# A change to a kernel

A Trainium2 kernel in raw Bass. Each change is traced through the code before it is run; then its result is given, and at the end why.

## The inputs

From the reference program:

~~~python
kernel_name = 'mk_flamingo_gated_d1_seqx_r4_26d503'
~~~

The reference program's inputs, by name, type and shape:

~~~text
x: float32 [4, 512, 512]
ctx_1024: float32 [4, 512, 256]
g_xattn: float32 [1]
g_ffn: float32 [1]
L0_xattn_in_proj_w: float32 [512, 256]
L0_xattn_conv_w: float32 [512, 4]
L0_xattn_conv_b: float32 [512]
L0_xattn_x_proj_w: float32 [48, 512]
L0_xattn_dt_proj_w: float32 [512, 16]
L0_xattn_dt_proj_b: float32 [512]
L0_xattn_A_log: float32 [512, 16]
L0_xattn_D: float32 [512]
L0_ffn_gate_weight: float32 [64, 512]
L0_ffn_inv_mapping: int32 [8, 8]
L0_ffn_mask_up_W: float32 [8, 512, 8]
L0_ffn_gate_W: float32 [8, 352, 512]
L0_ffn_gate_qa: float32 [8, 8, 8, 512]
L0_ffn_gate_qb: float32 [8, 8, 352, 8]
L0_ffn_gate_scale: float32 [8, 352]
L0_ffn_up_W: float32 [8, 352, 512]
L0_ffn_up_qa: float32 [8, 8, 8, 512]
L0_ffn_up_qb: float32 [8, 8, 352, 8]
L0_ffn_up_scale: float32 [8, 352]
L0_ffn_down_W: float32 [8, 512, 352]
L0_ffn_down_qa: float32 [8, 8, 8, 352]
L0_ffn_down_qb: float32 [8, 8, 512, 8]
L0_ffn_down_scale: float32 [8, 512]
L0_ffn_sh_gate_W: float32 [704, 512]
L0_ffn_sh_up_W: float32 [704, 512]
L0_ffn_sh_down_W: float32 [512, 704]
~~~

## The kernel

This version passes the check below. Parts that the changes do not touch are left out, as marked.

~~~python
from contextlib import ExitStack
import concourse.bass as bass
from concourse import mybir
F32 = mybir.dt.float32
F32R = mybir.dt.float32r
I32 = mybir.dt.int32
ALU = mybir.AluOpType
ACT = mybir.ActivationFunctionType
AX_X = mybir.AxisListType.X
P = 128
B, L, H = 4, 512, 512
HC = H // P
LC = L // P
DM = 256
NS, DR, TAPS = 16, 16, 4
NF, NK, NR = 8, 8, 8
# ... lines 17 to 19 left out
I = 352
# ... lines 21 to 28 left out
PRE_IN, PRE_XP, PRE_DT, PRE_ALL = 0, 2 * H, 3 * H, 4 * H
# ... lines 30 to 32 left out
C_ID, C_MA, C_MB, C_E, C_AL, C_CW, C_CB, C_DB, C_D, C_GW, C_GX, C_GF, C_IO, C_ALL = (
    0, 128, 129, 130, 162, 226, 242, 246, 250, 254, 510, 511, 512, 513)
def gated_ssm_moe(nc, x, ctxT, gu, dd, pre, rr, cst, inv, out):
    with ExitStack() as ctx:
        def sb(name, shape, dt=F32):
            return ctx.enter_context(nc.sbuf_tensor(name, shape, dt))
# ... lines 39 to 42 left out
        NB = NX * B
# ... lines 44 to 57 left out
        tile_of = {"gm0": gm[0], "gm1": gm[1], "gm2": gm[2], "dw": dwt, "dq": dqt, "qa": qat, "qb": qbn}
        width = {"gm0": PW[0], "gm1": PW[1], "gm2": PW[2], "dw": RAW, "dq": Q_D, "qa": HC * P, "qb": I}
        raw = [sb("raw%d" % k, [P, RAW]) for k in range(2)]
        with nc.sbuf_tensor("pr", [P, 2, PRE_ALL], F32R) as pr:
            pass
        raw += [sb("raw%d" % k, [P, RAW]) for k in (2, 3)]
        sb("pr_rest", [P, 2 * PRE_ALL - 2 * RAW])
        scr = {k: dram("scr_" + k, [NX if k[0] == "g" or k == "dw" else NF, P, 2 * width[k]]) for k in tile_of}
        scr_pr = dram("scr_pr", [P, 2 * PRE_ALL])
        scr_gq = dram("scr_gq", [NF, P, GQ])
        w_d = dram("w_d", [B, NE, L])
        ws_d = dram("ws_d", [NE, NR, L])
        bc_d = dram("bc_d", [B, NS, 2, L])
        cs = sb("cs", [P, C_GW + 3])
        pm = sb("pm", [NE, NE])
        a_neg = cs[:, C_AL:C_AL + HC * NS]
        cwh, cbh = sb("cwh", [P, HC * TAPS]), sb("cbh", [P, HC])
        gwx = sb("gwx", [P, HC, 3 * NE], F32R)
        sel2 = sb("sel2", [P, NE])
# ... lines 77 to 82 stand in the diff
        aw, dawf = sb("aw", [P, L]), sb("dawf", [P, L])
        inv_f = dawf[0:NE, 0:NE]
        awt, aw_h = sb("awt", [P, 4, L], F32R), sb("aw_h", [P, L], F32R)
        a_g, a_u, aw_g, aw_u = awt[:, 0], awt[:, 1], awt[:, 2], awt[:, 3]
        wsm = sb("wsm", [P, L], F32R)
        daw_s = sb("daw_s", [P, L], F32R)
        tt = sb("tt", [P, 2, L])
        muT = tt[:].rearrange("p a l -> p (a l)")[:, 0:HC * 3 * HALF].rearrange("p (c n) -> p c n", c=HC)
        hhl = sb("hhl", [P, 2, IC, L], F32R)
        hh, hl = hhl[:, 0], hhl[:, 1]
        delta, du = sb("delta", [P, HC, L]), sb("du", [P, HC, L])[:]
        yx = sb("yx", [P, HC, L + TAPS - 1])
# ... lines 95 to 103 stand in the diff
        sc = sb("sc", [P, LC, NE + 2])
        m8 = sb("m8", [P, LC, 8])
# ... lines 106 to 110 left out
        flat = ring[:, 2, 0:LC * NE].rearrange("p (g k) -> p g k", k=NK)
        fz = ring[:, 2, LC * NE:2 * LC * NE].rearrange("p (g k) -> p g k", k=NK)
        soft2 = wr[:, 1].rearrange("p (c a n) -> p c a n", c=LC, a=2)
        wdT = ring[0:NE, 2]
        wT = aw[0:NE, :]
        ss = wsm[:]
        ctx_raw = ring[:, 0:2]
        hold = [dqt[:].rearrange("p a n -> p (a n)")[:, m * L:(m + 1) * L] for m in range(HC - 1)]
        hold.append(qbx[:].rearrange("p a n -> p (a n)")[:, 0:L])
        ctx_h, ctx_l = hold[0:2], hold[2:4]
        u_h, u_l = [a_g, a_u, daw_s[:], aw_g], hold
        s_r, s_st = ring[:, 3].bitcast(F32R), a_g
        gw = ring[:, 3, 0:HC * NE].rearrange("p (c n) -> p c n", c=HC)
        inv_i = ring[0:NE, 3, HC * NE:HC * NE + NE].bitcast(I32)
# ... lines 125 to 131 left out
        xflat = xx[1][:].rearrange("p c l -> p (c l)")
        pre_raw = rep.rearrange("p n a l -> p (n a l)")[:, 0:PRE_ALL]
        rflat, gflat = rep.rearrange("p n a l -> p (n a l)"), ring.rearrange("p n l -> p (n l)")
        raw_0 = [
            ("gm0", 1, rflat[:, 0:1024], -1, -1, -1, -1), ("gm1", 1, rflat[:, 1024:2048], -1, -1, -1, -1),
            ("gm2", 1, rflat[:, 2048:2816], -1, -1, -1, -1), ("dw", 1, gflat[:, 0:1536], -1, -1, -1, -1),
            ("gm0", 2, xflat[:, 0:1024], -1, -1, 5, 6), ("gm1", 2, xflat[:, 1024:2048], -1, -1, 9, 10),
            ("gm2", 2, xflat[:, 0:768], 4, -1, 13, 14), ("qa", 2, xflat[:, 1536:2048], 5, -1, 16, 17),
# ... lines 140 to 146 stand in the diff
        b_q, b_g0, b_u0, b_g1, b_u1, b_d, b_a0, b_a1 = [bank("b_" + n) for n in
                                                        ("q", "g0", "u0", "g1", "u1", "d", "a0", "a1")]
        bg, bu = [b_g0, b_g1, b_g0], [b_u0, b_u1, b_u0]
        ba = [b_a0, b_a1]
        four = [b_g0, b_u0, b_g1, b_u1]
        b_yt = [b_a0, b_a1, b_d, b_q]
        ident = cs[:, C_ID:C_ID + P]
# ... lines 154 to 167 left out
        act_s0, pool_s0, pool_sc0, dma_pst, dma_prl = (
            sem(n) for n in ("act_s0", "pool_s0", "pool_sc0", "dma_pst", "dma_prl"))
        dma_rep = [sem("dma_rep%d" % k) for k in range(NREP)]
        dma_t = {k: sem("dma_" + k) for k in tile_of}
        dma_st = {k: sem("st_" + k) for k in tile_of}
        set_dve, set_act, act_gw = (sem(n) for n in ("set_dve", "set_act", "act_gw"))
# ... lines 174 to 183 left out
        act_da, pool_dbu, dve_scan, dve_p, pool_y, pe_ys = (
            sem(n) for n in ("act_da", "pool_dbu", "dve_scan", "dve_p", "pool_y", "pe_ys"))
# ... lines 186 to 188 left out
        dve_u, act_u, pool_ul, pe_xd, act_sr, act_bc, dve_s, pe_dt, act_abs, act_relu = (
            sem(n) for n in ("dve_u", "act_u", "pool_ul", "pe_xd", "act_sr", "act_bc", "dve_s", "pe_dt", "act_abs",
                             "act_relu"))
        dve_ul, dve_relu, dve_nx = (sem(n) for n in ("dve_ul", "dve_relu", "dve_nx"))
# ... lines 193 to 202 left out
        def need(eng, s_, v):
            if v > 0:
                eng.wait_ge(s_, v)
        def dt_bank(nb, m):
            return four[m] if nb == 0 else ba[(m + 1) % 2]
# ... lines 208 to 226 left out
        piece, slot_of, use_of, before = {}, [], [], []
# ... lines 228 to 256 left out
        def ready(eng, kind, s):
            if from_scratch(s):
                eng.wait_ge(dma_t[kind], loaded(kind, s))
            elif s == 0:
                eng.wait_ge(pool_s0, place_0[kind, 0] + 1)
            else:
                eng.wait_ge(lo_done[slot_of[piece[kind, s]]], use_of[piece[kind, s]])
# ... lines 264 to 277 left out
        def _(sp):
# ... lines 279 to 287 left out
            def raw_load(k):
                kind, s = in_order[k]
                if before[k] >= 0:
                    sp.wait_ge(lo_done[slot_of[k]], use_of[k] - 1)
                elif slot_of[k] < 2:
                    sp.wait_ge(pe_gp, 2 * NF)
                else:
                    sp.wait_ge(pe_dt, 2 * HC)
                    sp.wait_ge(dma_pst, 16)
                src = raw_of(kind, w_index(s))
                dst = raw[slot_of[k]]
                if kind[0] == "g":
                    dst = dst[:, 0:width[kind]].rearrange("p (a i) -> p a i", a=2 * HC)
                elif kind == "dq":
                    dst = dst[:, 0:D_ALL - D_QA]
                elif kind == "qb":
                    dst = dst[:, 0:2 * I]
                else:
                    dst = dst[:, 0:width[kind]]
                sp.dma_start(dst, src).then_inc(dma_raw[slot_of[k]], 16)
            def raw_load_0(n):
# ... lines 309 to 317 left out
                elif n > 5:
                    sp.wait_ge(pool_s0, gone + 1)
# ... lines 320 to 343 left out
            def store_0(n):
                sp.wait_ge(pool_s0, n + 1)
# ... lines 346 to 368 left out
            def stage(e, j):
                need(sp, pe_gp, 2 * (e - 1) + j + 1)
                sp.dma_start(raw[j][:, 0:HC * I], gu[e][:, j * HC * I:(j + 1) * HC * I]).then_inc(dma_stg[j], 16)
            def stage_mu(e):
                need(sp, pe_mu, e)
                sp.dma_start(stg_mu, rr[e][:, R_MU:R_MU + H]).then_inc(dma_mu, 16)
            def stage_qa(e):
                need(sp, pe_gq, e)
# ... lines 377 to 380 left out
            def gqa_load(s):
                r = rho(s)
                need(sp, pe_qa, r)
# ... lines 384 to 392 left out
            def w_load(s):
                r, b, e = rho(s), s // NX, s % NX - 2
                k = r % 2
                need(sp, dve_dawf, r - 1)
                need(sp, pe_qa, r)
                sp.wait_ge(dma_wst, 64 * (b + 1))
                src = w_d[b][e * NK:(e + 1) * NK, :].unsqueeze(1).broadcast_to([NK, NR, L])
# ... lines 400 to 420 left out
            def load_x(nb):
                if nb > 0:
                    sp.wait_ge(act_d_u, HC * (nb + 1))
                    sp.wait_ge(dve_du, 2 * (nb + 1))
# ... lines 425 to 431 stand in the diff
            def store_out(b):
                for k, tc in enumerate(DONE):
                    sp.wait_ge(dve_dn, LC * (NX * (b + 1) - 1) + k + 1)
                    sp.dma_start(out[b][tc * P:(tc + 1) * P, :], xx[b % 2][:, tc, :]).then_inc(dma_out, 16)
            sp.dma_start(cs[:, 0:C_GW], cst[:, 0:C_GW]).then_inc(dma_cst, 16)
            sp.dma_start(cs[:, C_GW:C_GW + 3], cst[:, C_GX:C_ALL]).then_inc(dma_cst, 16)
            sp.dma_start(gw, cst[:, C_GW:C_GX].rearrange("p (c n) -> p c n", c=HC)).then_inc(dma_cst, 16)
# ... lines 439 to 441 left out
            load_x(0)
            stage_mu(0)
            stage(0, 0)
            stage(0, 1)
# ... lines 446 to 449 left out
            sp.dma_start(ws_d[:, 3:NR, :], ss[0:NE].bitcast(F32).unsqueeze(1).broadcast_to([NE, NR - 3, L])
# ... lines 451 to 453 left out
            for e in range(1, NF):
                stage_mu(e)
                stage(e, 0)
# ... lines 457 to 466 stand in the diff
                if e == 5:
                    raw_load_0(10)
                    raw_load_0(11)
                    store_0(9)
                if e == 7:
# ... lines 472 to 481 stand in the diff
                    raw_load_0(8)
                    store_0(6)
                    store_0(7)
                elif e == 6:
# ... lines 486 to 490 left out
            sp.dma_start(scr_pr, pr[:].bitcast(F32).rearrange("p a n -> p (a n)")).then_inc(dma_pst, 16)
# ... lines 492 to 496 left out
                    stores[0] += 1
            def next_pieces(s, kinds):
# ... lines 499 to 505 stand in the diff
            for s in range(NB):
                b, i = divmod(s, NX)
                if i == 0 and b > 0:
                    store_out(b - 1)
                if s > 0:
                    next_pieces(s, ("dw",))
                if i > 2:
                    next_pieces(s, ("dq",))
                if s == NX - 1:
                    stores_to(len(in_order) - 1)
# ... lines 516 to 527 stand in the diff
                    w_store(b)
                    if b < B - 1:
                        sp.wait_ge(pe_xd, b + 2)
                    w_load(s + 1)
                    aw_load(s + 1)
                    next_pieces(s + 1, ("gm2",))
# ... lines 534 to 539 stand in the diff
                    next_pieces(s + 1, ("qa", "gm0", "gm1", "gm2"))
# ... lines 541 to 546 stand in the diff
                        load_ctx(b + 2)
            store_out(B - 1)
            sp.wait_ge(dma_out, 16 * LC * B)
        @block.tensor
        def _(pe):
            mm = nc.tensor.matmul
            def in_proj(nb, ms):
# ... lines 554 to 556 left out
                for m in ms:
# ... lines 558 to 560 left out
                    for c in range(DM // P):
                        o = PRE_IN + c * H + m * P
                        for w, v in three(pr[:, 0, o:o + P], pr[:, 1, o:o + P], ctx_h[c], ctx_l[c]):
                            i = mm(ba[m % 2][:], w, v, start=(n == 0), stop=(n == 5))
                            n += 1
                    i.then_inc(pe_in, 1)
            def x_proj(nb):
# ... lines 568 to 577 stand in the diff
                        n += 1
                i.then_inc(pe_xd, 1)
            def dt_proj(nb, ms):
                pe.wait_ge(dve_s, nb + 1)
                for m in ms:
                    if m == 1:
                        pe.wait_ge(act_bc, nb + 1)
                    if m >= 2 and nb > 0:
# ... lines 586 to 592 stand in the diff
                    pe.wait_ge(dve_y3, HC * nb + dc + 1)
                    for lc in range(LC):
                        i = nc.tensor.transpose(b_yt[lc][:, dc * P:(dc + 1) * P], du[:, dc, lc * P:(lc + 1) * P], ident)
                        if dc == HC - 1:
                            i.then_inc(pe_yt, 1)
            def xn_transposed_0():
                for k, tc in enumerate((0, 2, 1, 3)):
                    pe.wait_ge(dve_nx if tc >= 2 else act_nx, tc % 2 + 1)
                    for hc in range(HC):
                        i = nc.tensor.transpose(b_yt[hc][:, tc * P:(tc + 1) * P],
                                                delta[:, tc, hc * P:(hc + 1) * P], ident)
                        if k == LC - 1:
                            i.then_inc(pe_xnT, 1)
            def xn_transposed(nb, hcs):
                pe.wait_ge(act_nx, LC * nb + 2)
                for hc in hcs:
                    if hc >= 2:
                        pe.wait_ge(dve_xnl, HC * nb + hc - 1)
                    for tc in range(LC):
                        i = nc.tensor.transpose(ba[hc % 2][:, tc * P:(tc + 1) * P],
                                                delta[:, tc, hc * P:(hc + 1) * P], ident)
                    i.then_inc(pe_xnT, 1)
            def logits_T(b):
                if b > 0:
                    pe.wait_ge(dve_dn, LC * NX * b)
                else:
                    pe.wait_ge(act_gw, 3)
                n = 0
                for c in range(HC):
                    for w, v in ((gwx[:, c, 0:2 * NE], xn_h[:, c]), (gwx[:, c, NE:3 * NE], xn_l[:, c])):
                        i = mm(b_q[:], w, v, start=(n == 0), stop=(n == 2 * HC - 1))
                        n += 1
                i.then_inc(pe_lgT, 1)
            def logits(b):
                pe.wait_ge(act_lgT, b + 1)
                for tc in range(LC):
                    i = mm(b_q[:, tc * NE:(tc + 1) * NE], lgT[:, tc * P:(tc + 1) * P], sel2[:], start=True, stop=True)
                i.then_inc(pe_lg, 1)
            def weights_transposed(b):
                pe.wait_ge(dve_rt, ROUTE_STEPS * (b + 1))
                for tc in range(LC):
                    i = mm(b_q[0:NE, tc * P:(tc + 1) * P], wd[:, tc, :], ident, start=True, stop=True)
                i.then_inc(pe_wdT, 1)
            def places(b):
                pe.wait_ge(act_wdT, b + 1)
                for tc in range(LC):
                    i = mm(b_q[:, tc * NE:(tc + 1) * NE], wdT[:, tc * P:(tc + 1) * P], pm[:], start=True, stop=True)
                i.then_inc(pe_fl, 1)
            def soft_transposed(b):
                pe.wait_ge(dve_ft, FLAT_STEPS * (b + 1))
                for tc in range(LC):
                    i = nc.tensor.transpose(b_q[:, tc * P:(tc + 1) * P],
                                            soft2[:, tc, :, :].rearrange("p a k -> p (a k)"), ident)
                i.then_inc(pe_sT, 1)
            def mask_T(e):
                pe.wait_ge(dma_mu, 16 * (e + 1))
                need(pe, dve_gq, e)
                for c in range(HC):
                    i = nc.tensor.transpose(b_d[:, c * P:(c + 1) * P], stg_mu[:, c * P:(c + 1) * P], ident)
                i.then_inc(pe_mu, 1)
            def mask_products(e, k):
                if k == 0:
                    pe.wait_ge(act_mu, e + 1)
                if k == 4:
                    pe.wait_ge(dma_mq, 16 * (e + 1))
                    for c in range(HC):
                        i = mm(b_d[:, I:GQ], muT[:, c, 0:P], stg_qa[:, c * P:(c + 1) * P],
                               start=(c == 0), stop=(c == HC - 1), skip_group_check=True)
                    i.then_inc(pe_gq, 1)
                    return
                j = k // 2
                pe.wait_ge(dma_stg[j], 16 * (e + 1))
                for c in (2 * (k % 2), 2 * (k % 2) + 1):
                    cols = slice(0, P) if j == 0 else slice(HALF, 3 * HALF)
                    i = mm(b_d[:, 0:I], muT[:, c, cols], raw[j][:, c * I:(c + 1) * I],
                           start=(j == 0 and c == 0), stop=(j == 1 and c == HC - 1), skip_group_check=True)
                if k % 2:
                    i.then_inc(pe_gp, 1)
# ... lines 671 to 727 left out
            def qa_mask(s):
# ... lines 729 to 731 left out
                mm(b_q[:], gqa[:], wsm[:], start=False, stop=True).then_inc(pe_qa, 1)
# ... lines 733 to 772 left out
            def adapter_b(s, tc):
                t = slice(tc * P, (tc + 1) * P)
                mm(down_bank(s, tc)[:], daw_s[:, t], dqt[:, 0, QA:Q_D], start=False, stop=True).then_inc(pe_dn, 1)
# ... lines 776 to 867 left out
                    down(s, tc, (2,))
                    adapter_b(s, tc)
# ... lines 870 to 893 stand in the diff
            for b in range(B):
                more = b < B - 1
# ... lines 896 to 900 left out
        def _(act):
            def f(out_, in_, func, **k):
                return nc.scalar.activation(out_, in_, func, **k)
            def rounded(out_, in_):
                return f(out_, in_, ACT.Copy)
            def hi(kind, s):
                k = piece[kind, s]
# ... lines 908 to 911 left out
                need(act, dma_st[kind], stored(kind) * stored_before(kind, s))
                rounded(tile_of[kind][:, 0], raw[slot_of[k]][:, 0:width[kind]]).then_inc(act_hi[slot_of[k]], 1)
            def hi_0(n):
# ... lines 915 to 918 left out
                if n >= 4 and (kind[0] == "g" or kind == "dw"):
                    act.wait_ge(dma_st[kind], stored(kind) * (1 if s == 2 else 2))
                rounded(tile_of[kind][:, 0], src[:, 0:width[kind]]).then_inc(act_s0, 1)
            def exp_tile(nb, T):
                t = 64 * nb + T
                need(act, dve_scan, t - 1)
# ... lines 925 to 928 left out
            def rep_load(nb, n):
                N = NS * nb + n
                need(act, pool_dbu, 4 * (N - NREP + 1))
                need(act, act_c, N - NREP + 1)
                if N < NREP:
                    act.wait_ge(pool_s0, 3)
                act.wait_ge(dma_bc, 32 * (nb + 1))
                act.dma_start(rep[:, N % NREP], bc_d[nb][n].partition_broadcast(P)).then_inc(dma_rep[N % NREP], 16)
            def c_copy(nb, n):
                N = NS * nb + n
                act.wait_ge(dma_rep[N % NREP], 16 * (N // NREP + 1))
                need(act, dve_p, 4 * N)
                if n == 0 and nb > 0:
                    act.wait_ge(dve_dn, LC * (NX * (nb - 1) + 2))
                f(c_bank(nb)[:], rep[:, N % NREP, 1], ACT.Copy).then_inc(act_c, 1)
# ... lines 944 to 951 left out
            def round_ctx(nb):
                act.wait_ge(dma_ctx, 16 * (nb + 1))
                if nb > 0:
                    need(act, pe_dn, LC * NX * (nb - 1))
# ... lines 956 to 959 left out
            def in_evac(nb, ms):
                need(act, dve_y3, HC * nb)
# ... lines 962 to 966 left out
            def conv_tanh(nb, ms):
                act.wait_ge(pe_in, HC * (nb + 1))
                for m in ms:
                    act.wait_ge(dve_cv, 12 * nb + 6 * (m // 2) + 4 + m % 2 + 1)
                    f(du[:, m, :], delta[:, m, :], ACT.Tanh).then_inc(act_tc, 1)
            def u_hi(nb, ms):
                for m in ms:
                    act.wait_ge(dve_u, HC * nb + m + 1)
# ... lines 975 to 980 stand in the diff
                for k in range(2):
                    act.dma_start(bc_d[nb][:, k, :], bcs[DR + k * NS:DR + (k + 1) * NS, :]).then_inc(dma_bc, 16)
            def dt_evac(nb, ms):
                for m in ms:
                    act.wait_ge(pe_dt, HC * nb + m + 1)
                    bias = cs[:, C_DB + m:C_DB + m + 1]
                    f(du[:, m, :], dt_bank(nb, m)[:], ACT.Abs, bias=bias).then_inc(act_abs, 1)
                    if nb > 0:
                        f(delta[:, m, :], dt_bank(nb, m)[:], ACT.Relu, bias=bias).then_inc(act_relu, 1)
            def exp_abs(nb):
                for q in range(2):
                    act.wait_ge(act_abs, HC * nb + 2 * (q + 1))
                    f(du[:, half[q], :], du[:, half[q], :], ACT.Exp, scale=-1.0).then_inc(act_ev, 1)
            def log_w(nb):
                for q in range(2):
                    act.wait_ge(dve_w, 8 * nb + q + 1)
                    f(y[:, half[q], :], w_e[q], ACT.Ln).then_inc(act_ln, 1)
            def d_u(nb, ms):
                for m in ms:
                    act.wait_ge(dve_w, 8 * nb + 5 + m // 2 if nb > 0 else 4 + 3 * (m // 2))
                    f(y[:, m, :], u_of(nb)[:, m, :], ACT.Copy, scale=cs[:, C_D + m:C_D + m + 1]).then_inc(act_d_u, 1)
            def root(u):
                act.wait_ge(dve_st, STAT_STEPS * u + 5)
                f(st[:, 1, :], st[:, 0, :], ACT.Sqrt).then_inc(act_sqrt, 1)
# ... lines 1005 to 1010 left out
            def tanh_z(nb, c):
                act.wait_ge(act_zn, LC * nb + c + 1)
                act.wait_ge(dma_bc, 32 * (nb + 1))
                need(act, dve_z, LC * nb + c)
                need(act, dve_daw, NF * (nb - 1) + (4 if c < 2 else 5))
                f(zt[:], z[:, c], ACT.Tanh).then_inc(act_tz, 1)
# ... lines 1017 to 1021 left out
            def xn_hi(nb, hcs):
                need(act, pe_gu, IC * NX * nb)
# ... lines 1024 to 1044 left out
            def mu_copy(e):
                act.wait_ge(pe_mu, e + 1)
                need(act, pe_gq, e)
                f(muT[:, :, HALF:P].rearrange("p c (k r) -> p c k r", r=NR)[:, :, :, 0:3],
                  b_d[:].rearrange("p (c a r) -> p c a r", c=HC, r=NR)[:, :, 0:NK, 0:3], ACT.Copy).then_inc(act_mu, 1)
            def gq_round(e):
                act.wait_ge(pe_gq, e + 1)
                need(act, dma_gqs, 16 * (e - 1))
                rounded(gq_st[e % 2], b_d[:, 0:GQ]).then_inc(act_gq, 1)
            def tanh(s, m):
# ... lines 1055 to 1057 left out
                f(tt[0:w, m % 2, :], bg[m][0:w, :], ACT.Tanh, scale=0.5).then_inc(act_tanh, 1)
# ... lines 1059 to 1069 left out
            def place_hi(s):
                if s >= NX:
                    act.wait_ge(pe_gu, IC * s)
                    act.wait_ge(act_aw, rho(s) + 1)
                    for rows, g_ in ((slice(0, HALF), 0), (slice(HALF, P), 1)):
                        act.dma_start(awt[rows, g_:4:2].bitcast(F32),
                                      aw_h[rows].bitcast(F32).unsqueeze(1).broadcast_to([HALF, 2, L])).then_inc(dma_awt, 16)
# ... lines 1077 to 1133 left out
            def routed(b, e):
# ... lines 1135 to 1142 left out
                if split_here:
                    hi("dw", s)
# ... lines 1145 to 1149 left out
                if more and e == 0:
                    log_w(nb)
# ... lines 1152 to 1156 left out
                if more and e == 3:
                    root(2 * nb)
# ... lines 1159 to 1176 left out
                if more and e == NF - 1:
                    root(2 * nb + 1)
# ... lines 1179 to 1199 left out
            f(a_neg, cs[:, C_AL:C_AL + HC * NS], ACT.Exp).then_inc(set_act, 1)
            f(tgx[:], cs[:, C_GW:C_GW + 1], ACT.Tanh).then_inc(set_act, 1)
            round_ctx(0)
            act.wait_ge(dma_pre, 16)
            rounded(pr[:, 0, 0:PRE_XP], pre_raw[:, 0:PRE_XP]).then_inc(act_pre, 1)
            rounded(pr[:, 0, PRE_XP:PRE_ALL], pre_raw[:, PRE_XP:PRE_ALL]).then_inc(act_pre, 1)
            act.wait_ge(set_dve, SETUP_DVE)
# ... lines 1207 to 1243 stand in the diff
                if T in (8, 12, 16, 20):
                    tanh_z(0, (T - 8) // 4)
            root(1)
            norm_x1(0, (0, 1))
            xn_hi(0, range(HC))
            for b in range(B):
                shared_0(b, b < B - 1)
                shared_1(b, b < B - 1)
# ... lines 1252 to 1254 left out
        def _(pool):
# ... lines 1256 to 1258 left out
            def lo_piece(kind, s):
                k = piece[kind, s]
# ... lines 1261 to 1265 left out
            def lo_0(n, part):
# ... lines 1267 to 1272 left out
                if part == parts_0(n) - 1:
                    i.then_inc(pool_s0, 1)
            def scale_0(n):
# ... lines 1276 to 1279 left out
                v.tensor_tensor(q, q, s_, ALU.mult).then_inc(pool_sc0, 1)
            def scale(kind, s):
                k = piece[kind, s]
# ... lines 1283 to 1285 left out
                v.tensor_tensor(q, q, s_, ALU.mult).then_inc(pool_scale, 1)
# ... lines 1287 to 1290 left out
            def u_lo(nb, ms):
                for m in ms:
                    pool.wait_ge(act_u, HC * nb + m + 1)
                    lo(u_l[m], u_of(nb)[:, m, :], u_h[m]).then_inc(pool_ul, 1)
            def dbu(nb, T):
                t, N = 64 * nb + T, NS * nb + T // 4
                if T == 0 or T == 2:
                    pool.wait_ge(dve_du, 2 * nb + T // 2 + 1)
# ... lines 1299 to 1308 stand in the diff
                pool.wait_ge(dve_p, 64 * nb + T + 1)
                if T >= 4:
                    pool.wait_ge(pool_y, 64 * (nb - 1) + T - 3)
                yd = y[:, T % 4, :]
                v.tensor_tensor(yd, yd, ring[:, T % NRING], ALU.add).then_inc(pool_y, 1)
            ctx_lo(0)
# ... lines 1315 to 1327 stand in the diff
                    if T == raw_0[n][4]:
                        scale_0(n)
# ... lines 1330 to 1336 left out
            for b in range(B - 1):
                nb = b + 1
                ctx_lo(nb)
                u_lo(nb, range(HC))
# ... lines 1341 to 1369 left out
        def _(dve):
# ... lines 1371 to 1384 left out
            def lo_piece(kind, s):
                k = piece[kind, s]
                t = tile_of[kind]
                dve.wait_ge(act_hi[slot_of[k]], use_of[k])
# ... lines 1389 to 1400 stand in the diff
            def steps(nb, Ts):
                for T in Ts:
# ... lines 1403 to 1413 left out
            def scales(u, half_):
# ... lines 1415 to 1417 left out
                step(tt_(st[:, 3, :], st[:, 0, :], st[:, 2, :], ALU.mult))
                step(tt_(st[:, 4, :], st[:, 1, :], st[:, 3, :], ALU.add))
                step(v.reciprocal(st[:, 5, :], st[:, 4, :]))
                step(v.tensor_scalar(st[:, 6, :], st[:, 5, :], 1.0 if half_ else 2.0, None, ALU.mult))
                step(stt(st[:, 7, :], mv[:, :, 0], -1.0, st[:, 6, :], ALU.mult, ALU.mult))
            def conv(nb, pair):
                for j in range(TAPS - 1):
                    k = TAPS - 2 - j
                    for m in (2 * pair, 2 * pair + 1):
                        w = cwh[:, m * TAPS + k:m * TAPS + k + 1]
                        src = yx[:, m, k:k + L]
                        if j == 0:
                            dve.wait_ge(act_cv, HC * nb + m + 1)
                        else:
                            dve.wait_ge(dve_cv, 12 * nb + 6 * pair + 2 * (j - 1) + m % 2 + 1)
                        stt(delta[:, m, :], src, w, delta[:, m, :], ALU.mult, ALU.add).then_inc(dve_cv, 1)
            def make_u(nb, ms):
                if nb >= 2:
                    dve.wait_ge(dma_out, 16 * LC * (nb - 1))
                for m in ms:
                    dve.wait_ge(act_tc, HC * nb + m + 1)
                    stt(u_of(nb)[:, m, :], du[:, m, :], 1.0, delta[:, m, :], ALU.add, ALU.mult).then_inc(dve_u, 1)
            def lo_state(nb):
                dve.wait_ge(act_bc, nb + 1)
                stt(s_st, s_r.bitcast(F32), mlo[:], ba[0][:], ALU.mult, ALU.add).then_inc(dve_s, 1)
            def one_plus(nb):
                for q in range(2):
                    dve.wait_ge(act_ev, 2 * nb + q + 1)
                    v.tensor_scalar(w_e[q], du[:, half[q], :], 1.0, None, ALU.add).then_inc(dve_w, 1)
            def rest_of_w(nb):
                for q in range(2):
                    dve.wait_ge(act_ln, 2 * nb + q + 1)
                    stt(w_e[q], w_e[q], 1.0, du[:, half[q], :], ALU.subtract, ALU.subtract).then_inc(dve_w, 1)
# ... lines 1451 to 1458 left out
            def delta_u(nb):
                dve.wait_ge(dve_w, 8 * nb + 8)
                tt_(du, delta[:], u_of(nb)[:], ALU.mult).then_inc(dve_du, 2)
            def u_lo_0(ms):
                for m in ms:
                    dve.wait_ge(act_u, m + 1)
                    lo(u_l[m], u_of(0)[:, m, :], u_h[m]).then_inc(dve_ul, 1)
# ... lines 1466 to 1470 left out
            def softplus_0(q):
                dve.wait_ge(act_ln, q + 1)
                stt(w_e[q], w_e[q], 1.0, du[:, half[q], :], ALU.subtract, ALU.subtract).then_inc(dve_w, 1)
# ... lines 1474 to 1479 left out
                tt_(du[:, half[q], :], delta[:, half[q], :], u_of(0)[:, half[q], :], ALU.mult).then_inc(dve_du, 1)
# ... lines 1481 to 1485 left out
            def gate_z(nb, c):
                dve.wait_ge(act_tz, LC * nb + c + 1)
                stt(z[:, c], zt[:], 1.0, z[:, c], ALU.add, ALU.mult).then_inc(dve_z, 1)
            def gated(nb):
# ... lines 1490 to 1492 left out
                for dc in range(HC):
                    if nb == 0:
                        dve.wait_ge(pe_ys, 61 + dc)
                    src = four[dc][:] if nb == 0 else y[:, dc, :]
                    tt_(du[:, dc, :], src, z[:, dc], ALU.mult).then_inc(dve_y3, 1)
            def add_ssm(nb):
                for lc in range(LC):
                    dve.wait_ge(pe_yt, LC * nb + lc + 1)
                    xt = xx[nb % 2][:, lc, :]
                    stt(xt, b_yt[lc][:], tgx[:], xt, ALU.mult, ALU.add).then_inc(dve_x1, 1)
# ... lines 1503 to 1544 left out
            def soft_lo(b):
                dve.wait_ge(act_wT, b + 1)
                stt(ss, ss.bitcast(F32), mlo[:], b_q[:], ALU.mult, ALU.add).then_inc(dve_ss, 1)
            def hidden(s, m, mid=()):
# ... lines 1549 to 1551 left out
                stt(t, t, 1.0, bg[m][0:w, :], ALU.add, ALU.mult).then_inc(dve_g2, 1)
                dve.wait_ge(dve_g2, IC * s + m + 1)
                stt(t, t, 0.5, bu[m][0:w, :], ALU.mult, ALU.mult).then_inc(dve_h, 1)
# ... lines 1555 to 1558 left out
            def add_down(s, ks=range(LC)):
# ... lines 1560 to 1562 left out
                for k in ks:
# ... lines 1564 to 1567 left out
                    stt(xt, down_bank(s, tc)[:], s_, xt, ALU.mult, ALU.add).then_inc(dve_dn, 1)
            def aw_first(s):
# ... lines 1570 to 1573 left out
                tt_(aw[:], b_q[:], wr[:, r % 2], ALU.mult).then_inc(dve_aw, 1)
# ... lines 1575 to 1580 left out
            def daw_first(s):
                r = rho(s)
                dve.wait_ge(pe_a, r + 1)
                tt_(dawf[:], b_g0[:], wr[:, r % 2], ALU.mult).then_inc(dve_dawf, 1)
# ... lines 1585 to 1587 left out
            def gq_split(e):
                dve.wait_ge(act_gq, e + 1)
                g_ = gq_st[e % 2]
                stt(g_, g_.bitcast(F32), mr1[:], b_d[:, 0:GQ], ALU.mult, ALU.add).then_inc(dve_gq, 1)
# ... lines 1592 to 1692 left out
            v.tensor_scalar(cwh[:], cs[:, C_CW:C_CW + HC * TAPS], 0.5, None, ALU.mult).then_inc(set_dve, 1)
            v.tensor_scalar(cbh[:], cs[:, C_CB:C_CB + HC], 0.5, None, ALU.mult).then_inc(set_dve, 1)
            v.tensor_copy(inv_f, inv_i).then_inc(set_dve, 1)
            v.tensor_reduce(mr1[:], ident.rearrange("p (a r) -> p a r", r=NR)[:, :, 1], AX_X, ALU.add).then_inc(set_dve, 1)
            v.tensor_reduce(mlo[:], ident[:, HALF:P], AX_X, ALU.add).then_inc(set_dve, 1)
            tt_(sel2[:], ident[:, 0:NE], ident[:, NE:P], ALU.add).then_inc(set_dve, 1)
            dve.wait_ge(set_dve, 10)
            v.tensor_scalar(pm[:], inv_f, cs[0:NE, C_GW + 2:C_GW + 3], None, ALU.is_equal).then_inc(set_dve, 1)
            v.tensor_scalar(mr1[:], mr1[:], -1.0, None, ALU.mult).then_inc(set_dve, 1)
            v.tensor_scalar(mlo[:], mlo[:], -1.0, None, ALU.mult).then_inc(set_dve, 1)
            dve.wait_ge(set_act, 1)
            v.tensor_scalar(a_neg, a_neg, -1.0, None, ALU.mult).then_inc(set_dve, 1)
            dve.wait_ge(act_pre, 1)
            lo(pr[:, 1, 0:PRE_XP], pre_raw[:, 0:PRE_XP], pr[:, 0, 0:PRE_XP]).then_inc(dve_lo_in, 1)
            dve.wait_ge(dma_x, 16)
# ... lines 1708 to 1732 stand in the diff
            gated(0)
            add_ssm(0)
            variances(1)
# ... lines 1736 to 1738 left out
            for b in range(B):
                shared_0(b, b < B - 1)
                shared_1(b, b < B - 1)
# ... lines 1742 to 1744 left out
def kernel(**inputs):
# ... lines 1746 to 1784 left out
    xp[:, 0:DR + 2 * NS] = xp[:, HALF:HALF + DR + 2 * NS] = m["x_proj_w"].T
    dt = np.zeros((P, H), f32)
    dt[0:DR] = dt[HALF:HALF + DR] = m["dt_proj_w"].T
# ... lines 1788 to 1790 left out
    cst = np.concatenate([
        np.eye(P), 1 * (i % NR == 0) - 1 * ((i < HALF) & (i % NR == 1)), (i < HALF) & (i % NR == 1), i % HALF == DR + j,
# ... lines 1793 to 1807 left out
~~~

## The check

Each version is built for the chip and then run in the instruction-level simulator with its race detector on. The run must end, and the outputs must be finite and agree with the reference within bounds. A version can fail by a data race, a semaphore race, a deadlock, NaN or inf, wrong values, a read of memory that it has not written, or a refusal by the build. The simulator fills memory that was never written with NaN and refuses most reads of bytes that still belong to an earlier tile.

## Change 1, to the kernel above

~~~diff
--- before.py
+++ after.py
@@ -77,6 +77,8 @@
         mr1, mlo = sb("mr1", [P, 1]), sb("mlo", [P, 1])
         tgx, tgf = sb("tgx", [P, 1]), sb("tgf", [P, 1])
         xx = [sb("xx%d" % k, [P, LC, H]) for k in range(2)]
+        with nc.sbuf_tensor("ring_0", [P, 2 * HC, L], F32) as ring_0:
+            pass
         xnb = sb("xnb", [P, 2, HC, L], F32R)
         xn_h, xn_l = xnb[:, 0], xnb[:, 1]
         wr = sb("wr", [P, 2, L])
@@ -95,9 +97,11 @@
         y = yx[:, :, TAPS - 1:]
         z = sb("z", [P, HC, L])[:]
         zt = dawf
-        NREP, NRING = 3, 4
+        NREP, NRING, NRING_0 = 3, 4, 2 * HC
         rep = sb("rep", [P, NREP, 2, L])[:]
         ring = sb("ring", [P, NRING, L])[:]
+        def ring_at(nb, T):
+            return ring_0[:, T % NRING_0] if nb == 0 else ring[:, T % NRING]
         bst, mv = sb("bst", [P, LC, 6]), sb("mv", [P, LC, 2])
         st = sb("st", [P, 8, LC])
         mx = sb("mx", [P, LC])
@@ -140,7 +144,7 @@
             ("dq", 2, xflat[:, 0:1408], 6, 20, 21, 22), ("dw", 2, xflat[:, 0:1536], 8, -1, 28, 29),
             ("qb", 2, xflat[:, 1344:2048], 9, 36, 37, 38), ("gm0", 0, xflat[:, 0:1024], 9, -1, 40, 41),
             ("gm1", 0, xflat[:, 1024:2048], 10, -1, 44, 45), ("gm2", 0, xflat[:, 0:768], 11, -1, 48, 49),
-            ("dw", 0, xflat[:, 512:2048], 13, -1, 55, 57)]
+            ("dw", 0, xflat[:, 512:2048], 13, -1, 63, 62)]
         place_0 = {(k_, s_): n_ for n_, (k_, s_) in enumerate((q_[0], q_[1]) for q_ in raw_0)}
         def bank(name):
             return ctx.enter_context(nc.psum_tensor(name, [P, 512], F32))
@@ -425,7 +429,8 @@
                 sp.dma_start(xx[nb % 2][:], x[nb].rearrange("(c p) h -> p c h", p=P)).then_inc(dma_x, 16)
             def load_ctx(nb):
                 if nb == 1:
-                    sp.wait_ge(pe_ys, 64)
+                    sp.wait_ge(pool_s0, 4)
+                    sp.wait_ge(dve_s, 1)
                 elif nb > 1:
                     sp.wait_ge(pool_y, 64 * (nb - 1))
                 sp.dma_start(ctx_raw, ctxT[nb].rearrange("p (c l) -> p c l", c=DM // P)).then_inc(dma_ctx, 16)
@@ -457,10 +462,10 @@
                 if e == 3:
                     raw_load_0(7)
                     store_0(5)
+                stage(e, 1)
                 if e == 6:
                     raw_load_0(12)
                     store_0(10)
-                stage(e, 1)
                 if e == 4:
                     raw_load_0(9)
                     store_0(8)
@@ -472,10 +477,9 @@
                     raw_load_0(14)
                     store_0(13)
                 stage_qa(e)
-                if e == 1:
+                if e == 2:
                     raw_load_0(4)
                     raw_load_0(5)
-                elif e == 2:
                     raw_load_0(6)
                     store_0(4)
                 elif e == 3:
@@ -499,7 +503,7 @@
                 for kind in kinds:
                     if from_scratch(s):
                         load(kind, s)
-                    else:
+                    elif before[piece[kind, s]] >= 0:
                         k = piece[kind, s]
                         stores_to(before[k])
                         raw_load(k)
@@ -516,12 +520,13 @@
                     sp.dma_start(pr[:].bitcast(F32).rearrange("p a n -> p (a n)"), scr_pr).then_inc(dma_prl, 16)
                 if i == 0 and b == 0:
                     load_ctx(1)
-                if i == 3 and b < B - 1:
-                    load_x(b + 1)
                 if s + 1 == NB:
                     break
                 if i == 0:
                     next_pieces(s + 1, ("gm0", "gm1", "gm2"))
+                    if b == 0:
+                        raw_load(0)
+                        raw_load(1)
                 elif i == 1:
                     gqa_load(s + 1)
                     next_pieces(s + 1, ("qa", "gm0", "gm1"))
@@ -534,6 +539,9 @@
                     gq_load(s + 1)
                     next_pieces(s + 1, ("qb",))
                     next_pieces(s + 1, ("dq",))
+                    if b == 0:
+                        raw_load(2)
+                        raw_load(3)
                 elif i < NX - 1:
                     w_load(s + 1)
                     gqa_load(s + 1)
@@ -541,6 +549,8 @@
                     gq_load(s + 1)
                     next_pieces(s + 1, ("qb",))
                     aw_load(s + 1)
+                    if i == 3 and b < B - 1:
+                        load_x(b + 1)
                 else:
                     next_pieces(s + 1, ("gm0", "gm1", "gm2"))
                     if b + 2 < B:
@@ -568,10 +578,10 @@
                 pe.wait_ge(act_cv, HC * (nb + 1))
                 n = 0
                 for c in range(HC):
-                    if nb == 0 and c > 0:
-                        pe.wait_ge(dve_ul, c)
+                    if nb == 0:
+                        pe.wait_ge(dve_ul, c + 1)
                     else:
-                        pe.wait_ge(pool_ul, max(1, HC * nb - 3 + c + 1))
+                        pe.wait_ge(pool_ul, HC * (nb - 1) + c + 1)
                     o = PRE_XP + c * P
                     for w, v in three(pr[:, 0, o:o + P], pr[:, 1, o:o + P], u_h[c], u_l[c]):
                         i = mm(ba[0][:], w, v, start=(n == 0), stop=(n == 11))
@@ -586,7 +596,7 @@
                         relu_done(pe, nb, m - 1)
                     o = PRE_DT + m * P
                     mm(dt_bank(nb, m)[:], pr[:, 0, o:o + P], s_st, start=True, stop=False)
-                    mm(dt_bank(nb, m)[:], pr[0:DR, 1, o:o + P], s_st[0:DR, :], start=False, stop=True
+                    mm(dt_bank(nb, m)[:], pr[:, 1, o:o + P], s_st, start=False, stop=True
                        ).then_inc(pe_dt, 1)
             def y_transposed(nb):
                 for dc in range(HC):
@@ -870,24 +880,30 @@
             pe.wait_ge(set_dve, SETUP_DVE)
             pe.wait_ge(dve_lo_in, 1)
             in_proj(0, range(HC))
+            mask_T(0)
+            for k in range(2):
+                mask_products(0, k)
             pe.wait_ge(pool_lo_x, 1)
             x_proj(0)
+            mask_products(0, 2)
             dt_proj(0, range(HC))
-            mask_T(0)
+            for k in (3, 4):
+                mask_products(0, k)
+            mask_T(1)
             for k in range(5):
-                mask_products(0, k)
+                mask_products(1, k)
             for T in range(64):
-                e, p = T // 9 + 1, T % 9
-                if e < NF and p == 0:
+                e, p = T // 10 + 2, T % 10
+                if e < NF and p == 2:
                     mask_T(e)
-                if e < NF and 2 <= p < 7:
-                    mask_products(e, p - 2)
+                if e < NF and 4 <= p < 9:
+                    mask_products(e, p - 4)
                 if T < HC:
                     pe.wait_ge(act_d_u, T + 1)
                     pe.wait_ge(dve_relu, HC)
                     mm(four[T][:], ident, y[:, T, :], start=True, stop=False, skip_group_check=True)
                 pe.wait_ge(dve_p, T + 1)
-                mm(four[T % 4][:], ident, ring[:, T % NRING], start=False, stop=(T >= 60),
+                mm(four[T % 4][:], ident, ring_at(0, T), start=False, stop=(T >= 60),
                    skip_group_check=True).then_inc(pe_ys, 1)
             y_transposed(0)
             xn_transposed_0()
@@ -975,6 +991,8 @@
                     rounded(u_h[m], u_of(nb)[:, m, :]).then_inc(act_u, 1)
             def state_rows(nb):
                 act.wait_ge(pe_xd, nb + 1)
+                if nb == 0:
+                    act.wait_ge(act_gw, 3)
                 rounded(s_r, ba[0][:]).then_inc(act_sr, 1)
                 f(bcs, ba[0][0:HALF, :], ACT.Copy).then_inc(act_bc, 1)
                 act.wait_ge(act_bc, nb + 1)
@@ -1207,37 +1225,37 @@
             rounded(gwx[:, :, NE:2 * NE], gw).then_inc(act_gw, 1)
             rounded(gwx[:, :, 2 * NE:3 * NE], aw[:, 0:HC * NE].rearrange("p (c n) -> p c n", c=HC)).then_inc(act_gw, 1)
             rounded(ss, aw[:]).then_inc(act_z0, 1)
-            root(0)
-            f(tgf[:], cs[:, C_GW + 1:C_GW + 1 + 1], ACT.Tanh).then_inc(set_act, 1)
             in_evac(0, range(HC))
             conv_tanh(0, (0, 1))
+            mu_copy(0)
             hi_0(0)
             hi_0(1)
             conv_tanh(0, (2, 3))
             u_hi(0, range(HC))
             hi_0(2)
             hi_0(3)
+            root(0)
+            f(tgf[:], cs[:, C_GW + 1:C_GW + 1 + 1], ACT.Tanh).then_inc(set_act, 1)
             state_rows(0)
             dt_evac(0, range(HC))
             exp_abs(0)
+            log_w(0)
+            gq_round(0)
             for n in range(NREP):
                 rep_load(0, n)
-            log_w(0)
-            mu_copy(0)
             d_u(0, (0, 1))
             exp_tile(0, 0)
+            mu_copy(1)
             for T in range(64):
                 exps(0, (T,))
                 if T == 0:
                     d_u(0, (2, 3))
                 if T == 4:
                     norm_z(0)
-                if T % 9 == 2 and T // 9 + 1 < NF:
-                    mu_copy(T // 9 + 1)
-                if T == 1:
-                    gq_round(0)
-                if T % 9 == 0 and T > 0:
-                    gq_round(T // 9)
+                if T % 10 == 1:
+                    gq_round(T // 10 + 1)
+                if T % 10 == 3 and T // 10 + 2 < NF:
+                    mu_copy(T // 10 + 2)
                 for n in range(4, len(raw_0)):
                     if T == raw_0[n][5]:
                         hi_0(n)
@@ -1299,10 +1317,10 @@
                 if T % 4 == 0:
                     pool.wait_ge(dma_rep[N % NREP], 16 * (N // NREP + 1))
                 if nb == 0:
-                    need(pool, pe_ys, T - NRING + 1)
+                    need(pool, pe_ys, T - NRING_0 + 1)
                 elif T >= NRING:
                     pool.wait_ge(pool_y, 64 * (nb - 1) + T - NRING + 1)
-                v.tensor_tensor(ring[:, T % NRING], du[:, T % 4, :], rep[:, N % NREP, 0], ALU.mult).then_inc(pool_dbu, 1)
+                v.tensor_tensor(ring_at(nb, T), du[:, T % 4, :], rep[:, N % NREP, 0], ALU.mult).then_inc(pool_dbu, 1)
             def add_y(nb, T):
                 if T == 0:
                     pool.wait_ge(act_d_u, HC * (nb + 1))
@@ -1315,13 +1333,13 @@
             pool.wait_ge(act_pre, 2)
             o = slice(PRE_XP, PRE_ALL)
             lo(pr[:, 1, o], pre_raw[:, o], pr[:, 0, o]).then_inc(pool_lo_x, 1)
-            u_lo(0, (0,))
+            pool.wait_ge(dve_ul, HC)
             for n in range(4):
                 lo_0(n, 0)
             pool.wait_ge(pool_s0, 4)
             dbu(0, 0)
             dbu(0, 1)
-            for T in range(64):
+            for T in range(65):
                 if T + 2 < 64:
                     dbu(0, T + 2)
                 for n in range(4, len(raw_0)):
@@ -1389,12 +1407,12 @@
                 lo(t[:, 1], raw[slot_of[k]][:, 0:width[kind]], t[:, 0]).then_inc(lo_done[slot_of[k]], 1)
             def scan(nb, T):
                 t = 64 * nb + T
-                w = ring[:, T % NRING]
+                w = ring_at(nb, T)
                 dve.wait_ge(act_da, t + 1)
                 dve.wait_ge(pool_dbu, t + 1)
                 v.tensor_tensor_scan(w, ba[T % 2][:], w, 0.0, ALU.mult, ALU.add).then_inc(dve_scan, 1)
             def c_mult(nb, T):
-                w = ring[:, T % NRING]
+                w = ring_at(nb, T)
                 dve.wait_ge(dve_scan, 64 * nb + T + 1)
                 dve.wait_ge(act_c, NS * nb + T // 4 + 1)
                 tt_(w, w, c_bank(nb)[:], ALU.mult).then_inc(dve_p, 1)
@@ -1708,25 +1726,24 @@
             for c in range(LC):
                 row_sums(0, xx[0], c)
             variances(0)
+            conv(0, 0)
+            conv(0, 1)
+            make_u(0, range(HC))
+            u_lo_0(range(HC))
             dve.wait_ge(act_gw, 1)
             lo(gwx[:, :, 0:NE], gw, gwx[:, :, NE:2 * NE]).then_inc(act_gw, 1)
             scales(0, True)
-            conv(0, 0)
-            conv(0, 1)
-            make_u(0, range(HC))
-            u_lo_0((1, 2, 3))
             dve.wait_ge(set_act, 3)
             lo_state(0)
             relu_0()
             one_plus(0)
             softplus_0(0)
+            gq_split(0)
             softplus_0(1)
             for T in range(64):
                 steps(0, (T,))
-                if T == 1:
-                    gq_split(0)
-                if T % 9 == 0 and T > 0:
-                    gq_split(T // 9)
+                if T % 10 == 1:
+                    gq_split(T // 10 + 1)
                 if T in (10, 14, 18, 22):
                     gate_z(0, (T - 10) // 4)
             c_mult(0, 63)
~~~

### Trace

1. The diff, hunk by hunk.
 - `ring_0`, [P, 8, L], opened and closed just before `xnb`; `ring_at`, `NRING_0 = 8`.
 - `raw_0[14]`: hi/lo trips 55, 57 become 63, 62.
 - `load_ctx(1)`: `pe_ys` 64 becomes `pool_s0` 4 and `dve_s` 1.
 - Setup queue on SP: `stage(e, 1)` ahead of `raw_load_0(12)`; loads 4 and 5 move to e == 2.
 - `next_pieces` skips pieces with `before < 0`; `raw_load(0..3)` become explicit; `load_x` goes later.
 - `x_proj` waits are renumbered; `dt_proj`'s second matmul takes 128 rows.
 - The mask work is re-timed on PE, ACT and DVE (`b_d`, `muT`, `gq_st`).
 - `state_rows(0)` waits `act_gw` 3; `root(0)` and `tgf` go later.
 - Pool: `u_lo(0, (0,))` becomes a `dve_ul` wait; `dbu` depth is 8; `range(65)`.
 - DVE: conv and u ahead of `lo(gwx)`; `u_lo_0` covers all four.

2. `ring_0` memory. It is 8·512·4 = 16384 bytes; `xnb`, [P, 2, 4, 512], is also 16384, allocated next, so the two coincide and space does not grow. `xn_hi(0)` fills `xnb` after `xn_transposed_0`, which PE issues after all 64 `pe_ys` matmuls; PE matmuls complete in program order, and each waited for `dve_p, T + 1`. So every scan, product and PE read of `ring_0` is ahead of the first `xnb` write. Earlier setup views such as `stg_mu` and `gq_st` are defined in lines left out, so an alias there cannot be checked.

3. `ring_0` slots. T = 0..7 need no wait (T-8+1 ≤ 0). T = 8 writes slot 0 after `pe_ys` 1, matmul T = 0. T = 35 uses slot 3 after 28, matmul T = 27. T = 63 uses slot 7 after 56, matmul T = 55. Scan, product, Pool write and PE read all use `ring_at(0, T)`, and the first access is Pool's write. No stale `ring` name remains in the printed nb = 0 path.

4. `load_ctx(1)` writes `ring[:, 0:2]`. The last nb = 0 user there is `raw_0[3]`, `gflat[:, 0:1536]`, slots 0 to 2. Pool's fourth `pool_s0` is the end of `lo_0(3)`, which needs hi. The scan ring no longer lives there, so dropping `pe_ys` 64 uncovers nothing. `flat`, `wdT` and `s_r` are in slots 2 and 3.

5. Does `s_r` (slot 3) overwrite `gw` while the moved `lo(gwx...)` still reads it? `act_gw` gets two from ACT and one from DVE; `act.wait_ge(act_gw, 3)` needs all three. Cycle? DVE reaches that `lo` after `u_lo_0`, which needs `u_hi`, earlier on ACT. DVE's next `scales(0, True)` needs `root(0)`, also ahead of `state_rows`; `set_act` 3 comes from `tgf`, ahead too. It runs through.

6. Renumbered `pool_ul`. Pool adds none for nb = 0, so nb = 1 needs 1..4: `HC*(nb-1)+c+1` gives exactly that, and nb = 3 gives 9..12. `dve_ul` reaches 4 and is waited at 1..4. Pool's `dve_ul` 4 depends on `u_hi`, behind `hi_0(0)` and `hi_0(1)`; `pool_lo_x`, which must precede reuse of `pre_raw`, is incremented before this wait.

7. `dt_proj` values. `mlo` is -1 on rows 64 and up, 0 below, so `s_st` holds the high part, then the residue. `dt` has the weights at rows 0..15 and 64..79, zero elsewhere in the printed lines. The 128-row product is W_l·x_h + W_l·x_l, one small term more than before. `stt(s_st, ...)` writes all rows. Operands stay F32R in SBUF.

8. Masks before the scan. PE: `mask_T(0)`, products 0 and 1, `x_proj`, 2, `dt_proj`, 3 and 4. These write `b_d` only; the projections use `ba` and `four`, so the open `b_d` group is not disturbed. `mu_copy(0)` follows `conv_tanh(0, (0, 1))`, which does not need `x_proj`. `mask_T(1)` needs `dve_gq` 1: `gq_split(0)` follows `softplus_0(0)`, which needs `act_ln` 1; ACT's `gq_round(0)` follows `log_w(0)`, whose `dve_w` 1 and 2 both come from `one_plus`. `pe_gq` 1 follows `dt_proj`. `mu_copy(1)` waits behind `d_u(0, (0, 1))`, needing `dve_w` 4 from `softplus_0(0)`, before `gq_split`. No loop closes.

9. Masks in the scan. Splits and rounds at T = 1, 11, ..., 61 give e = 1..7. PE's `mask_T` at T = 2, 12, ..., 52 gives 2..7; copies at 3, ..., 53 the same. At T = 2, `mask_T(2)` needs `dve_gq` 2, from DVE trip 1, and PE passing T = 1 does not stop that. At T = 32, `mask_T(5)` needs split 4, at T = 31. Last, round 7 at T = 61 needs `pe_gq` 8, product k = 4 at T = 58. `b_d` is handed over by `pe_mu`, `act_mu`, `pe_gq`, `act_gq`, `dve_gq`.

10. SP against those trips. e = 2: `stage_qa(2)` needs `pe_gq` 2, before the scan, then loads 4 and 5 for ACT T = 5 and 9. `raw_load_0(6)` and `store_0(4)` wait for Pool T = 6 or so; `mask_T(3)` is at T = 12. e = 6: `stage(6, 1)` needs `pe_gp` 12, PE T = 37; load 12 then needs `pool_s0` 11, about T = 38, ahead of its hi at 44. e = 7: load 14 needs piece 13, about T = 49 or 50, ahead of 63. Each wait looks backwards.

11. Is lo at 62 before hi at 63 a deadlock? Pool issues its last `dbu`, T = 63, in trip 61. Blocking at 62 therefore holds up nothing that ACT needs to reach 63. Three parts would run at 62, 63 and 64, which fits `range(65)`; the body of `parts_0` is left out.

12. Later loads. `raw_load(0)` and `(1)` wait for `pe_gp` 16, so the staged weights are consumed. `(2)` and `(3)` overlay `pr` and wait for `pe_dt` 8 and `dma_pst` 16. They sit after the loads for s = 2, apart from its `dw`. Could PE need that `dw` before `dt_proj(1)`? ACT does `log_w(nb)` in `routed` e = 0, which needs `dt_proj(1)` well before; its exact place on PE is left out. The later `load_x` only delays SP past the s = 4 loads; `root(2 * nb)` is at e == 3, two experts on.

13. Weighing. No printed line gives a fault. The riskiest new access is Pool's `dbu` into bytes shared with `xnb`; `need(pool, pe_ys, T - NRING_0 + 1)` closes the slot reuse, and PE order before `xn_transposed_0` closes the later `xnb` write. Remaining doubts are unseen aliases of setup buffers (a data race) and SP's blocking at s = 1 (a deadlock). The forecast is a pass.

Verdict before the run: it passes the check (chance of passing: 72 in 100).

### Result

The version passed the check. It also gave the right result on a Trainium2 chip.

## Why change 1 passed

A near version failed with a data race:

~~~text
RaceCondition: Single-core race (core 0)
WRITE(ring) without proper synchronization with prior op READ(ring) which is DVE instruction #45, but this WRITE is only synchronized with DVE instructions through #44.
Prior Instruction I-13500 : DVE TensorTensor wait:S[act_gw]>=1 out=[dt.float32r@gwx_set:[[768, 128], [192, 4], [1, 64]]] in=[dt.float32@ring_set+1536:[[2048, 128], [1, 256]], dt.float32@gwx_set+64:[[768, 128], [192, 4], [1, 64]]] op=AluOpType.subtract  update:S[act_gw]++1
[cut]
~~~

From that version to this one:

~~~diff
--- before.py
+++ after.py
@@ -992,4 +992,6 @@
             def state_rows(nb):
                 act.wait_ge(pe_xd, nb + 1)
+                if nb == 0:
+                    act.wait_ge(act_gw, 3)
                 rounded(s_r, ba[0][:]).then_inc(act_sr, 1)
                 f(bcs, ba[0][0:HALF, :], ACT.Copy).then_inc(act_bc, 1)
~~~

`gw` and `s_r` both start in ring slot 3: `gw = ring[:, 3, 0:HC*NE]`, 4·64 = 256 elements from 3·512 = 1536, which is the message's `ring_set+1536` with `[1, 256]`. DVE reads `gw` in `lo(gwx[:, :, 0:NE], ...)`; ACT overwrites the slot in `rounded(s_r, ba[0][:])`.

Before the change that `lo` stood ahead of `conv` and `u_lo_0`. ACT's wait on `pe_xd` reached back through `x_proj` and `dve_ul` to DVE work issued after it, so the read was covered. The change moves the `lo` behind `u_lo_0(range(HC))`. `pe_xd` now vouches for DVE only up to the last `u_lo_0`, which fits the message's "through #44", with #45 the TensorTensor reading `ring`. The message does not name the writer; likely it is `rounded(s_r, ...)`.

`act.wait_ge(act_gw, 3)` closes it: the printed increments are two from ACT and one on the DVE `lo` itself, so 3 includes that read. ACT reaches this wait after `u_hi`, `root(0)` and the `tgf` activation, so DVE can get there and no cycle forms.

The rule, shown by the message and in line with the Trainium skill's big-picture page: engines run independently, so a write over another engine's read needs a semaphore wait that reaches that read, directly or through a chain such as the old one by way of `pe_xd`.

The trace in hindsight. The forecast was right. Step 5 decided it: it asked whether `s_r` overwrites `gw` while the moved `lo` reads it, and closed it with `act_gw` 3. It did not say that `pe_xd` stops at `u_lo_0`, and step 13 named the `ring_0` and `xnb` overlap as riskiest instead. Steps 2, 11 and 12 rested partly on left-out lines (setup aliases, `parts_0`, the place of `dt_proj(1)`), and step 8 took `dve_w` 4 from partly hidden lines. The pass settles for the simulator the doubts about aliases and SP blocking; the chip run gave the right result.

To carry over. When a read of a shared buffer is moved later on its engine, recheck the next writer's wait: an indirect chain that covered the old place may end before the new one, and then the writer needs a wait that reaches that read, directly or through a chain, such as one on a semaphore counting that read itself.
